# A change to a kernel

A Trainium2 kernel in Tile for eight cores. Each change is traced through the code before it is run; then its result is given, and at the end why.

## The inputs

From the reference program:

~~~python
kernel_name = 'mk_perceiver_d1_seqx_r2_49ff15'
~~~

The reference program's inputs, by name, type and shape, before any split over the cores:

~~~text
x: bfloat16 [1, 512, 512]
ctx_768: bfloat16 [1, 8192, 384]
L0_xattn_Wq: bfloat16 [512, 1024]
L0_xattn_Wk: bfloat16 [384, 1024]
L0_xattn_Wv: bfloat16 [384, 1024]
L0_xattn_Wo: bfloat16 [1024, 512]
L0_xattn_bo: bfloat16 [512]
L0_attn_Wq: bfloat16 [512, 512]
L0_attn_Wk: bfloat16 [512, 512]
L0_attn_Wv: bfloat16 [512, 512]
L0_attn_Wo: bfloat16 [512, 512]
L0_ffn_router_w: bfloat16 [512, 8]
L0_ffn_w_in: bfloat16 [8, 512, 512]
L0_ffn_b_in: bfloat16 [8, 512]
L0_ffn_w_out: bfloat16 [8, 512, 512]
L0_ffn_b_out: bfloat16 [8, 512]
~~~

## The kernel

This version passes the check below. Lines that stand in the diff are not repeated here, as marked.

~~~python
import math
import ml_dtypes
import numpy as np
import concourse.bass as bass
import concourse.tile as tile
from concourse import mybir
BF = mybir.dt.bfloat16
F32 = mybir.dt.float32
ACT = mybir.ActivationFunctionType
ALU = mybir.AluOpType
GROUPS = [list(range(8))]
NC = 8
EPS = 1e-5
BIG = 3.0e38
def input_shard_spec():
    ax = ("core_a", "core_b", "hbm")
    return {
        "x": (None, ax, None),
        "ctx_768": (None, ax, None),
        "L0_attn_Wq": (ax, None),
        "L0_attn_Wk": (ax, None),
        "L0_attn_Wv": (ax, None),
        "L0_attn_Wo": (ax, None),
    }
def _tables():
    bf = ml_dtypes.bfloat16
    cst = np.zeros((128, 272), np.float32)
    cst[:, 0:128] = np.eye(128)
    for r in range(8):
        for xx in range(16):
            cst[16 * r + xx, 128 + xx] = 1.0
    cst[:, 144:272] = 1.0
    inv = (1.0 / 10000.0 ** (np.arange(0, 32, 2, dtype=np.float32) / np.float32(32))).astype(np.float32)
    pos = np.arange(512, dtype=np.float32)
    fr = np.outer(pos, inv).astype(np.float32)
    cos, sin = np.cos(fr), np.sin(fr)
    rope = np.zeros((8, 128, 4, 64), np.float32)
    sc = -1.0 / math.sqrt(32.0)
    for d in range(128):
        j = d % 32
        f = j % 16
        sg = -1.0 if j < 16 else 1.0
        for r in range(8):
            p = slice(64 * r, 64 * r + 64)
            rope[r, d, 0] = cos[p, f]
            rope[r, d, 1] = sg * sin[p, f]
            rope[r, d, 2] = cos[p, f] * sc
            rope[r, d, 3] = sg * sin[p, f] * sc
    mask = np.zeros((8, 128, 4, 8, 16), np.float32)
    t, r, xx = np.meshgrid(np.arange(4), np.arange(8), np.arange(16), indexing="ij")
    tok = 64 * r + 16 * t + xx
    for c in range(8):
        for i in range(128):
            mask[c, i] = np.where(tok > 64 * c + i % 64, BIG, 0.0)
    return cst.astype(bf), rope.reshape(8, 128, 256), mask.reshape(8, 128, 512).astype(bf)
class Kernel:
    def __init__(self, tc, ins, outs):
        self.tc, self.nc, self.ins, self.outs = tc, tc.nc, ins, outs
    def load(self):
        nc, sp, ins = self.nc, self.sp, self.ins
        cst, rope, mask = _tables()
# ... lines 62 to 163 stand in the diff
            (recv,) = cc.sems
            inc = cc.remote_dma_broadcast_einops(dst, src, remote_sem=recv, **kw)
# ... lines 166 to 172 stand in the diff
        for g in range(2):
            for c in range(4):
                o = (4 * g + c) * 128
                nc.tensor.transpose(ps[:, o : o + 128], self.aw[:, g, 128 * c : 128 * c + 128], self.ident)
        nc.vector.tensor_copy(wt[:, 0].rearrange("p c o -> p (c o)"), ps[:, 0:512])
        nc.vector.tensor_copy(wt[:, 2].rearrange("p c o -> p (c o)"), ps[:, 512:1024])
        sv = wt[:, 0].rearrange("p c (h u j) -> p (c h) u j", u=2, j=16)
# ... lines 180 to 197 stand in the diff
        nc = self.nc
# ... lines 199 to 341 stand in the diff
        self.x2 = sp.tile([64, 512], F32, tag="xb", name="x2")
# ... lines 343 to 352 stand in the diff
        nc.vector.tensor_scalar(nm[:], top[:, 0:1], -1.0, None, ALU.mult)
        ex = sp.tile([64, 8], F32, name="ex")
        es = sp.tile([64, 1], F32, name="es")
        nc.scalar.activation(out=ex[:], in_=lg[0:64, 0:8], func=ACT.Exp, bias=nm[:], accum_out=es[:])
        mk = sp.tile([64, 8], F32, name="mk")
        nc.vector.scalar_tensor_tensor(out=mk[:], in0=lg[0:64, 0:8], scalar=top[:, 1:2], in1=ex[:], op0=ALU.is_ge, op1=ALU.mult)
        er = sp.tile([64, 1], F32, name="er")
# ... lines 360 to 391 stand in the diff
                e = 2 * b + u
# ... lines 393 to 405 stand in the diff
            self.load()
# ... lines 407 to 413 stand in the diff
def kernel(tc: tile.TileContext, ins: dict, outs: list) -> None:
    Kernel(tc, ins, outs).run()
~~~

## The check

Each version is built for the chip and then run in the instruction-level simulator with its race detector on. The run must end, and the outputs must be finite and agree with the reference within bounds. A version can fail by a data race, a semaphore race, a deadlock, NaN or inf, wrong values, a read of memory that it has not written, or a refusal by the build. The simulator fills memory that was never written with NaN and refuses most reads of bytes that still belong to an earlier tile. Tile gives a tile its slot at its first write; tiles of one tag take their slots in the order in which the code first writes them, while other ready work may be reordered; a deadlock over slots is found when the kernel is built. The race detector takes semaphore waits and drains, with what follows from them, as order. Queue order serves between TensorE's matmuls and transposes, except in the row-tile case below; on another engine it does not order a compute instruction's write after an earlier compute instruction's read, whatever the distance. It also counts as data races, when nothing orders them, two engines on one PSUM bank and 32-partition quadrant, reads included; two matmuls from different row tiles of one tiling mode into one bank and quadrant; and two Pool instructions in which different Q7 cores both read or both write the same 16 partitions, the cores being counted from each operand's start partition. A wait on an engine's compute instruction covers its earlier compute instructions. Most reads of SBUF or PSUM bytes last written under another tensor's name are refused, padding included.

## Change 1, to the kernel above

~~~diff
--- before.py
+++ after.py
@@ -62,102 +62,136 @@
         cst_d = nc.inline_tensor(cst, name="cst_tab")
         rope_d = nc.inline_tensor(rope, name="rope_tab")
         mask_d = nc.inline_tensor(mask, name="mask_tab")
-        S = nc.sync
+        S, A = nc.sync, nc.scalar
+        pid = nc.sync.partition_id()
         self.x0 = sp.tile([64, 512], BF, name="x0")
         S.dma_start(out=self.x0[:], in_=ins["x"][0])
         self.cst = sp.tile([128, 272], BF, name="cst")
-        nc.scalar.dma_start(out=self.cst[:], in_=cst_d[:, :])
+        A.dma_start(out=self.cst[:], in_=cst_d[:, :])
         self.ctx = [sp.tile([128, 4, 384], BF, tag="cx", name=f"ctx{i}", bufs=2) for i in range(2)]
         cv = ins["ctx_768"][0].rearrange("(k p) c -> p k c", p=128)
-        for i in range(2):
-            S.dma_start(out=self.ctx[i][:], in_=cv[:, 4 * i : 4 * i + 4, :])
+        wqv = ins["L0_xattn_Wq"][:, :].rearrange("(c p) n -> p c n", p=128)
+        wkv = ins["L0_xattn_Wk"][:, :].rearrange("(c p) n -> p c n", p=128)
+        wvv = ins["L0_xattn_Wv"][:, :].rearrange("(c p) n -> p c n", p=128)
         self.wq = sp.tile([128, 4, 1024], BF, tag="wq", name="wq")
-        nc.scalar.dma_start(out=self.wq[:], in_=ins["L0_xattn_Wq"][:, :].rearrange("(c p) n -> p c n", p=128))
-        self.wk = sp.tile([128, 3, 1024], BF, name="wk")
-        S.dma_start(out=self.wk[:], in_=ins["L0_xattn_Wk"][:, :].rearrange("(c p) n -> p c n", p=128))
-        self.wv = sp.tile([128, 3, 1024], BF, name="wv")
-        S.dma_start(out=self.wv[:], in_=ins["L0_xattn_Wv"][:, :].rearrange("(c p) n -> p c n", p=128))
+        self.wk = [sp.tile([128, 3, n], BF, name=f"wk{n}") for n in (256, 768)]
+        self.wv = [sp.tile([128, 3, n], BF, name=f"wv{n}") for n in (256, 768)]
+        S.dma_start(out=self.ctx[0][:], in_=cv[:, 0:4, :])
+        A.dma_start(out=self.wk[0][:], in_=wkv[:, :, 0:256])
+        S.dma_start(out=self.ctx[1][:], in_=cv[:, 4:8, :])
+        A.dma_start(out=self.wq[:, :, 0:512], in_=wqv[:, :, 0:512])
+        S.dma_start(out=self.wv[0][:], in_=wvv[:, :, 0:256])
+        A.dma_start(out=self.wq[:, :, 512:1024], in_=wqv[:, :, 512:1024])
+        S.dma_start(out=self.wk[1][:], in_=wkv[:, :, 256:1024])
+        S.dma_start(out=self.wv[1][:], in_=wvv[:, :, 256:1024])
         self.aw = sp.tile([128, 2, 512], BF, name="aw")
         for k, n in enumerate(("Wq", "Wk", "Wv", "Wo")):
             S.dma_start(out=self.aw[64 * (k % 2) : 64 * (k % 2) + 64, k // 2, :], in_=ins[f"L0_attn_{n}"][:, :])
-        self.bo = sp.tile([64, 512], BF, name="bo")
+        self.bo = sp.tile([64, 512], BF, tag="xn", name="bo")
         S.dma_start(out=self.bo[:], in_=ins["L0_xattn_bo"][:].unsqueeze(0).to_broadcast([64, 512]))
-        self.wo = sp.tile([128, 8, 512], BF, name="wo")
-        S.dma_start(out=self.wo[:], in_=ins["L0_xattn_Wo"][:, :].rearrange("(c p) n -> p c n", p=128))
-        pid = nc.sync.partition_id()
         self.rope = sp.tile([128, 4, 64], F32, name="rope")
         S.dma_start(out=self.rope[:].rearrange("p a b -> p (a b)"), in_=rope_d[bass.ds(pid, 1), :, :].rearrange("o p f -> (o p) f"))
         self.mask = sp.tile([128, 512], BF, name="mask")
         S.dma_start(out=self.mask[:], in_=mask_d[bass.ds(pid, 1), :, :].rearrange("o p f -> (o p) f"))
-        self.wr = sp.tile([128, 4, 8], BF, name="wr")
-        S.dma_start(out=self.wr[:], in_=ins["L0_ffn_router_w"][:, :].rearrange("(c p) n -> p c n", p=128))
-        self.bin = sp.tile([8, 512], BF, name="bin")
-        S.dma_start(out=self.bin[:], in_=ins["L0_ffn_b_in"][:, :])
-        self.bout = sp.tile([8, 512], BF, name="bout")
-        S.dma_start(out=self.bout[:], in_=ins["L0_ffn_b_out"][:, :])
-        self.win, self.wout = [], []
-        for e in range(8):
-            w = sp.tile([128, 4, 512], BF, name=f"win{e}")
-            S.dma_start(out=w[:], in_=ins["L0_ffn_w_in"][e].rearrange("(c p) n -> p c n", p=128))
-            self.win.append(w)
-        for e in range(8):
-            w = sp.tile([128, 4, 512], BF, name=f"wout{e}")
-            S.dma_start(out=w[:], in_=ins["L0_ffn_w_out"][e].rearrange("(c p) n -> p c n", p=128))
-            self.wout.append(w)
+        self.wrb = sp.tile([128, 4, 8], BF, name="wrb")
+        S.dma_start(out=self.wrb[:], in_=ins["L0_ffn_router_w"][:, :].rearrange("(c p) n -> p c n", p=128))
+        self.bin = sp.tile([128, 512], BF, name="bin")
+        nc.gpsimd.memset(self.bin[:], 0.0)
+        S.dma_start(out=self.bin[0:8, :], in_=ins["L0_ffn_b_in"][:, :])
+        self.bout = sp.tile([128, 512], BF, name="bout")
+        nc.gpsimd.memset(self.bout[:], 0.0)
+        S.dma_start(out=self.bout[0:8, :], in_=ins["L0_ffn_b_out"][:, :])
+        self.wo = sp.tile([128, 8, 512], BF, name="wo")
+        self.win = [sp.tile([128, 4, 512], BF, name=f"win{e}") for e in range(8)]
+        self.wout = [sp.tile([128, 4, 512], BF, name=f"wout{e}") for e in range(8)]
+        wov = ins["L0_xattn_Wo"][:, :].rearrange("(c p) n -> p c n", p=128)
+        self.bulk = [(self.wo[:, 0:4, :], wov[:, 0:4, :]), (self.wo[:, 4:8, :], wov[:, 4:8, :])]
+        self.bulk += [(self.win[e][:], ins["L0_ffn_w_in"][e].rearrange("(c p) n -> p c n", p=128)) for e in range(8)]
+        self.bulk += [(self.wout[e][:], ins["L0_ffn_w_out"][e].rearrange("(c p) n -> p c n", p=128)) for e in range(8)]
         self.ident = self.cst[:, 0:128]
         self.sel = self.cst[:, 128:144]
-        self.ones = self.cst[:, 144:272]
         self.mhalf = sp.tile([128, 1], F32, name="mhalf")
         nc.gpsimd.memset(self.mhalf[:], -0.5)
+        self.id32 = sp.tile([64, 64], F32, name="id32")
+        nc.gpsimd.tensor_copy(self.id32[:], self.cst[0:64, 0:64])
+        self.wr = sp.tile([128, 4, 8], F32, name="wr")
+        nc.gpsimd.tensor_copy(self.wr[:], self.wrb[:])
+    def load_bulk(self, behind):
+        if not self.bulk:
+            return
+        dst, src = self.bulk.pop(0)
+        d = self.nc.sync.dma_start(out=dst, in_=src)
+        self.after(d, behind)
+    def after(self, late, early):
+        self.tc.add_manual_dep(late.ins, early.ins.name, mybir.DependencyInfo(mybir.DependencyClass.Sync, mybir.DependencyReason.DATA), reason="paced load")
+    def wcol(self, w, c, j):
+        return w[0][:, c, 128 * j : 128 * j + 128] if j < 2 else w[1][:, c, 128 * j - 256 : 128 * j - 128]
     def kvbank(self, dt=F32):
-        return self.pp.tile([128, 512 if dt is F32 else 1024], dt, tag="kv", name="kvb", bufs=2)
+        return self.pp.tile([128, 512 if dt is F32 else 1024], dt, tag="kv", name="kvb", bufs=1)
     def sbank(self):
-        return self.pp.tile([128, 2, 512], F32, tag="s", name="sb", bufs=2)
-    def obank(self, a):
-        return self.pp.tile([128, 512], F32, tag=f"o{a}", name=f"ob{a}", bufs=1)
-    def layernorm(self, src, tag):
+        return self.pp.tile([128, 2, 512], F32, tag="s", name="sb", bufs=3)
+    def obank(self):
+        return self.pp.tile([128, 512], F32, tag="o", name="ob", bufs=1)
+    def warm(self, n, cols=512):
+        if n:
+            d = self.sbank()
+            for _ in range(n):
+                self.nc.tensor.matmul(d[:, 0, 0:cols], lhsT=self.wo[:, 0, 0:128], rhs=self.wo[:, 1, 0:cols], start=True, stop=True)
+    def layernorm(self, src, tag, fp32=False, bank=None, fill=0):
         nc, sp = self.nc, self.sp
         st = sp.tile([64, 6], F32, name=f"st{tag}")
         nc.vector.bn_stats(out=st[:], in_=src)
         mv = sp.tile([64, 2], F32, name=f"mv{tag}")
         nc.vector.bn_aggr(out=mv[:], in_=st[:])
         ve = sp.tile([64, 1], F32, name=f"ve{tag}")
-        nc.gpsimd.tensor_scalar(ve[:], mv[:, 1:2], EPS, None, ALU.add)
+        nc.vector.tensor_scalar(ve[:], mv[:, 1:2], EPS, None, ALU.add)
         rs = sp.tile([64, 1], F32, name=f"rs{tag}")
         nc.gpsimd.tensor_tensor(rs[:], ve[:], self.mhalf[0:64, :], op=ALU.pow)
-        xn = sp.tile([64, 512], BF, tag="xn", name="xn")
+        dt = F32 if fp32 else BF
+        xn = sp.tile([64, 512], dt, tag="xf" if fp32 else "xn", name=f"xn{tag}")
         nc.vector.tensor_scalar(xn[:], src, mv[:, 0:1], rs[:], ALU.subtract, ALU.mult)
-        ps = self.kvbank(BF)
+        if fill:
+            self.warm(fill)
+        ps = self.kvbank(dt)
+        ident = self.id32[:] if fp32 else self.ident[0:64, 0:64]
         for c in range(4):
-            nc.tensor.transpose(ps[:, 64 * c : 64 * c + 64], xn[:, 128 * c : 128 * c + 128], self.ident[0:64, 0:64])
+            nc.tensor.transpose(ps[:, 64 * c : 64 * c + 64], xn[:, 128 * c : 128 * c + 128], ident)
         xt = sp.tile([128, 4, 64], BF, name=f"xt{tag}")
         nc.vector.tensor_copy(xt[:].rearrange("p c t -> p (c t)"), ps[:, 0:256])
-        return xt
+        if not fp32:
+            return xt
+        x32 = sp.tile([128, 4, 64], F32, name=f"x32{tag}")
+        nc.scalar.copy(x32[:].rearrange("p c t -> p (c t)"), ps[:, 0:256])
+        return xt, x32
     def front(self):
         nc, sp = self.nc, self.sp
-        xt = self.layernorm(self.x0[:], "a")
-        ps = self.kvbank()
-        for d in range(8):
-            for c in range(4):
-                nc.tensor.matmul(ps[:, 64 * d : 64 * d + 64], lhsT=self.wq[:, c, 128 * d : 128 * d + 128], rhs=xt[:, c, :], start=c == 0, stop=c == 3)
-        qm = sp.tile([128, 512], BF, name="qm")
-        nc.vector.tensor_copy(qm[:], ps[:])
-        self.qall = sp.tile([128, 8, 512], BF, name="qall")
-        self.allgather(self.qall[:], qm[:])
         self.xb = sp.tile([64, 512], F32, tag="xb", name="xb")
         nc.gpsimd.tensor_tensor(self.xb[:], self.x0[:], self.bo[:], op=ALU.add)
+        xt = self.layernorm(self.x0[:], "a")
+        self.qall = []
+        ps = self.sbank()
+        for h in range(2):
+            for d in range(4):
+                for c in range(4):
+                    nc.tensor.matmul(ps[:, h, 64 * d : 64 * d + 64], lhsT=self.wq[:, c, 512 * h + 128 * d : 512 * h + 128 * d + 128], rhs=xt[:, c, :], start=c == 0, stop=c == 3)
+            qm = sp.tile([128, 256], BF, name=f"qm{h}")
+            nc.vector.tensor_copy(qm[:], ps[:, h, 0:256])
+            qa = sp.tile([128, 8, 256], BF, name=f"qall{h}")
+            self.allgather(qa[:], qm[:])
+            self.qall.append(qa)
     def ctx_transpose(self):
         nc, sp = self.nc, self.sp
         self.ctxT = [sp.tile([128, 3, 512], BF, name=f"ctxT{i}") for i in range(2)]
         for i in range(2):
+            ps = self.sbank()[:].rearrange("p a n -> p (a n)").bitcast(BF)
             for c in range(3):
-                ps = self.kvbank(BF)
                 for k in range(4):
-                    nc.tensor.transpose(ps[:, 128 * k : 128 * k + 128], self.ctx[i][:, k, 128 * c : 128 * c + 128], self.ident)
+                    o = 512 * c + 128 * k
+                    nc.tensor.transpose(ps[:, o : o + 128], self.ctx[i][:, k, 128 * c : 128 * c + 128], self.ident)
                 if c % 2 == 0:
-                    nc.vector.tensor_copy(self.ctxT[i][:, c, :], ps[:, 0:512])
+                    nc.vector.tensor_copy(self.ctxT[i][:, c, :], ps[:, 512 * c : 512 * c + 512])
                 else:
-                    nc.scalar.copy(self.ctxT[i][:, c, :], ps[:, 0:512])
+                    nc.scalar.copy(self.ctxT[i][:, c, :], ps[:, 512 * c : 512 * c + 512])
     def exchange(self, dst, src, **kw):
         tc = self.tc
         with tc.collective(replica_groups=GROUPS, shared_outs=[dst], sems=1) as cc:
@@ -166,7 +200,7 @@
             cc.wait_inc(recv, inc, acquire=[dst])
     def allgather(self, dst, src):
         self.exchange(dst, src, repeat="R p f -> S p R f")
-    def weights_exchange(self):
+    def weights_exchange(self, cc):
         nc, sp = self.nc, self.sp
         wt = sp.tile([128, 3, 4, 128], BF, name="wt")
         ps = self.kvbank(BF)
@@ -180,18 +214,16 @@
         dv = wt[:, 1].rearrange("p c (h u j) -> p (c h) u j", u=2, j=16)
         nc.gpsimd.tensor_copy(dv[:, :, 0, :], sv[:, :, 1, :])
         nc.gpsimd.tensor_copy(dv[:, :, 1, :], sv[:, :, 0, :])
-        self.wt = sp.tile([128, 3, 4, 2, 512], BF, name="wtall")
         dv = self.wt[:].rearrange("p g c w (r o) -> p (g c w) r o", r=8)
         sv = wt[:].rearrange("p g c (w o) -> p (g c w) o", w=2)
-        with self.tc.collective(replica_groups=GROUPS, shared_outs=[self.wt[:]], sems=2) as cc:
-            for h in range(2):
-                inc = cc.remote_dma_broadcast_einops(dv[:, 12 * h : 12 * h + 12], sv[:, 12 * h : 12 * h + 12], remote_sem=cc.sems[h], repeat="R p m o -> S p m R o")
-                cc.wait_inc(cc.sems[h], inc, acquire=[self.wt[:]])
+        for h in range(2):
+            inc = cc.remote_dma_broadcast_einops(dv[:, 12 * h : 12 * h + 12], sv[:, 12 * h : 12 * h + 12], remote_sem=cc.sems[8 + h], repeat="R p m o -> S p m R o")
+            cc.wait_inc(cc.sems[8 + h], inc, acquire=[self.wt[:]])
     def proj_k(self, j, i):
         nc = self.nc
         ps = self.kvbank()
         for c in range(3):
-            nc.tensor.matmul(ps[:], lhsT=self.wk[:, c, 128 * j : 128 * j + 128], rhs=self.ctxT[i][:, c, :], start=c == 0, stop=c == 2)
+            nc.tensor.matmul(ps[:], lhsT=self.wcol(self.wk, c, j), rhs=self.ctxT[i][:, c, :], start=c == 0, stop=c == 2)
         self.KT[j, i] = self.sp.tile([128, 512], BF, tag=f"KT{i}", name=f"KT{i}", bufs=2)
         nc.vector.tensor_copy(self.KT[j, i][:], ps[:])
     def proj_v(self, j, i):
@@ -199,143 +231,197 @@
         ps = self.kvbank()
         for k in range(4):
             for c in range(3):
-                nc.tensor.matmul(ps[:, 128 * k : 128 * k + 128], lhsT=self.ctxT[i][:, c, 128 * k : 128 * k + 128], rhs=self.wv[:, c, 128 * j : 128 * j + 128], start=c == 0, stop=c == 2)
+                nc.tensor.matmul(ps[:, 128 * k : 128 * k + 128], lhsT=self.ctxT[i][:, c, 128 * k : 128 * k + 128], rhs=self.wcol(self.wv, c, j), start=c == 0, stop=c == 2)
         self.V[j, i] = self.sp.tile([128, 4, 2, 65], BF, tag=f"V{i}", name=f"V{i}", bufs=2)
         nc.gpsimd.memset(self.V[j, i][:, :, :, 64:65], 1.0)
         nc.vector.tensor_copy(self.V[j, i][:, :, :, 0:64], ps[:].rearrange("p (k a d) -> p k a d", k=4, a=2))
     def alloc_kv(self):
-        nc, sp = self.nc, self.sp
+        sp = self.sp
         self.KT, self.V = {}, {}
-        self.recv = [sp.tile([128, 4, 130], BF, name=f"recv{j}") for j in range(8)]
+        self.recv = [sp.tile([128, 4, 256], BF, name=f"recv{j}") for j in range(8)]
+        self.wt = sp.tile([128, 3, 4, 2, 512], BF, name="wtall")
         self.OT = [sp.tile([128, 64], BF, name=f"OT{j}") for j in range(8)]
-        self.rinv = sp.tile([128, 8, 64], F32, name="rinv")
-    def scores(self, j, k):
-        nc = self.nc
+    def qk(self, u):
+        nc = self.nc
+        j, hq, kp = u // 8, (u // 4) % 2, u % 4
         s = self.sbank()
-        for a in range(2):
-            p = slice(64 * a, 64 * a + 64)
-            q = self.qall[p, :, 64 * j : 64 * j + 64].rearrange("p r (t x) -> p t r x", t=4)
-            nc.tensor.matmul(s[:, a, :], lhsT=self.KT[j, k // 4][p, 128 * (k % 4) : 128 * (k % 4) + 128], rhs=q, start=True, stop=True)
-        P = self.sp.tile([128, 2, 512], BF, tag="P", name="P", bufs=3)
-        nc.scalar.activation(out=P[:], in_=s[:], func=ACT.Exp, scale=0.125)
-        return P
-    def pv(self, j, k, P, O):
-        nc = self.nc
-        for a in range(2):
+        for i in range(2):
+            k = 2 * kp + i
+            for a in range(2):
+                p = slice(64 * a, 64 * a + 64)
+                q = self.qall[j // 4][p, :, 64 * (j % 4) + 32 * hq : 64 * (j % 4) + 32 * hq + 32].rearrange("p r (t x) -> p t r x", t=2)
+                nc.tensor.matmul(s[:, a, 256 * i : 256 * i + 256], lhsT=self.KT[j, k // 4][p, 128 * (k % 4) : 128 * (k % 4) + 128], rhs=q, start=True, stop=True)
+        P = self.sp.tile([128, 2, 512], BF, tag="P", name="P", bufs=4)
+        self.exps[u] = nc.scalar.activation(out=P[:], in_=s[:], func=ACT.Exp, scale=0.125)
+        self.P[u] = P
+    def pv(self, u, cc):
+        nc = self.nc
+        j, hq, kp = u // 8, (u // 4) % 2, u % 4
+        if kp == 0:
+            self.O = self.obank()
+        P, O = self.P.pop(u), self.O
+        for i in range(2):
+            k = 2 * kp + i
+            for a in range(2):
+                for t in range(2):
+                    o = 65 * (2 * t + a)
+                    nc.tensor.matmul(O[:, o : o + 65], lhsT=P[:, a, 256 * i + 128 * t : 256 * i + 128 * t + 128], rhs=self.V[j, k // 4][:, k % 4, a, :], start=(k == 0 and a == 0 and t == 0), stop=(k == 7), skip_group_check=True)
+        if kp == 3:
+            if hq == 0:
+                self.osb = self.sp.tile([128, 4, 4, 64], BF, tag="osb", name="osb", bufs=2)
+            osb = self.osb
+            ov = O[:, 0:260].rearrange("p (t a f) -> p t a f", t=2, a=2)
+            nc.vector.tensor_copy(osb[:, 2 * hq : 2 * hq + 2, 0:2, :], ov[:, :, :, 0:64])
+            nc.vector.tensor_copy(osb[:, 2 * hq : 2 * hq + 2, 2:4, :], ov[:, :, :, 64:65].to_broadcast([128, 2, 2, 64]))
+            if hq == 1:
+                inc = cc.remote_dma_broadcast_einops(self.recv[j][:], osb[:].rearrange("p t a f -> p t (a f)"), remote_sem=cc.sems[j], rearrange="R (S p) t f -> S (R p) t f")
+                cc.wait_inc(cc.sems[j], inc, acquire=[self.recv[j][:]])
+    def combine(self, j):
+        nc = self.nc
+        ps = self.kvbank()
+        r = self.recv[j]
+        for g in (1, 0):
             for t in range(4):
-                nc.tensor.matmul(O[a][:, 65 * t : 65 * t + 65], lhsT=P[:, a, 128 * t : 128 * t + 128], rhs=self.V[j, k // 4][:, k % 4, a, :], start=(k == 0 and t == 0), stop=(k == 7), skip_group_check=True)
-    def send_o(self, j, O, cc):
-        nc = self.nc
-        osb = self.sp.tile([128, 4, 130], BF, tag="osb", name="osb", bufs=3)
-        for a in range(2):
-            nc.vector.tensor_copy(osb[:, :, 64 * a : 64 * a + 64], O[a][:, 0:260].rearrange("p (t f) -> p t f", t=4)[:, :, 0:64])
-            nc.vector.tensor_copy(osb[:, :, 128 + a : 129 + a], O[a][:, 0:260].rearrange("p (t f) -> p t f", t=4)[:, :, 64:65])
-        inc = cc.remote_dma_broadcast_einops(self.recv[j][:], osb[:], remote_sem=cc.sems[j], rearrange="R (S p) t f -> S (R p) t f")
-        cc.wait_inc(cc.sems[j], inc, acquire=[self.recv[j][:]])
-    def combine(self, j):
-        nc = self.nc
-        ps = self.kvbank()
-        r = self.recv[j][:]
-        for t in range(4):
-            for a in range(2):
-                nc.tensor.matmul(ps[64 * a : 64 * a + 64, 64 + 16 * t : 80 + 16 * t], lhsT=r[:, t, 128 + a : 129 + a].to_broadcast([128, 64]), rhs=self.sel, start=True, stop=True)
-        for t in range(4):
-            nc.tensor.matmul(ps[:, 16 * t : 16 * t + 16], lhsT=r[:, t, 0:128], rhs=self.sel, start=True, stop=True)
-        nc.vector.reciprocal(self.rinv[:, j, :], ps[:, 64:128])
-        nc.vector.tensor_tensor(self.OT[j][:], ps[:, 0:64], self.rinv[:, j, :], op=ALU.mult)
+                nc.tensor.matmul(ps[:, 64 * g + 16 * t : 64 * g + 16 * t + 16], lhsT=r[:, t, 128 * g : 128 * g + 128], rhs=self.sel, start=True, stop=True)
+        rinv = self.sp.tile([128, 64], F32, tag="rinv", name="rinv", bufs=2)
+        if True:
+            cb = self.sp.tile([128, 128], F32, tag="comb", name="comb", bufs=2)
+            nc.vector.tensor_copy(cb[:], ps[:, 0:128])
+            nc.vector.reciprocal(rinv[:], cb[:, 64:128])
+            nc.vector.tensor_tensor(self.OT[j][:], cb[:, 0:64], rinv[:], op=ALU.mult)
     def cross(self):
         nc, tc = self.nc, self.tc
+        self.exps, self.P = {}, {}
         for i in range(2):
             self.proj_k(0, i)
+        for i in range(2):
             self.proj_v(0, i)
-        with tc.collective(replica_groups=GROUPS, shared_outs=[r[:] for r in self.recv], sems=8) as cc:
-            prev = None
-            for j in range(8):
-                O = [self.obank(a) for a in range(2)]
-                for k in range(8):
-                    P = self.scores(j, k)
-                    if prev is not None:
-                        self.pv(*prev)
-                        if prev[1] == 7:
-                            self.send_o(prev[0], prev[3], cc)
-                    prev = (j, k, P, O)
-                    if j < 7 and k in (1, 2, 3, 4):
-                        (self.proj_k if k < 3 else self.proj_v)(j + 1, (k + 1) % 2)
-                    if j > 0 and k == 6:
+        with tc.collective(replica_groups=GROUPS, shared_outs=[r[:] for r in self.recv] + [self.wt[:]], sems=10) as cc:
+            with tc.manual_schedule(engines={mybir.EngineType.PE}):
+                self.qk(0)
+                for s in range(32):
+                    j, r = s // 4, s % 4
+                    for u in (2 * s + 1, 2 * s + 2):
+                        if u < 64:
+                            self.qk(u)
+                    if r == 2 and j > 0:
                         self.combine(j - 1)
-                if j == 7:
-                    self.wops = self.kvbank()
-                    for m in range(7):
-                        self.wo_mm(m)
-            self.pv(*prev)
-            self.send_o(prev[0], prev[3], cc)
-        self.combine(7)
+                    if s > 0:
+                        self.pv(2 * s - 1, cc)
+                    if j < 7:
+                        (self.proj_k if r < 2 else self.proj_v)(j + 1, r % 2)
+                    elif r == 3:
+                        self.wops = self.kvbank()
+                        for m in range(7):
+                            self.wo_mm(m)
+                    self.pv(2 * s, cc)
+                    if s == 5:
+                        self.weights_exchange(cc)
+                    if s >= 2:
+                        self.load_bulk(self.exps[2 * s])
+                self.pv(63, cc)
+        self.combine7()
+    def combine7(self):
+        nc = self.nc
+        ps = self.obank()
+        r = self.recv[7]
+        for g in (1, 0):
+            for t in range(4):
+                nc.tensor.matmul(ps[:, 64 * g + 16 * t : 64 * g + 16 * t + 16], lhsT=r[:, t, 128 * g : 128 * g + 128], rhs=self.sel, start=True, stop=True)
+        rinv = self.sp.tile([128, 64], F32, tag="rinv", name="rinv", bufs=2)
+        nc.vector.reciprocal(rinv[:], ps[:, 64:128])
+        nc.vector.tensor_tensor(self.OT[7][:], ps[:, 0:64], rinv[:], op=ALU.mult)
         self.wo_mm(7)
         self.x1 = self.sp.tile([64, 512], F32, tag="x1", name="x1")
         nc.vector.tensor_tensor(self.x1[:], self.wops[0:64, :], self.xb[:], op=ALU.add)
     def wo_mm(self, m):
         self.nc.tensor.matmul(self.wops[0:64, :], lhsT=self.OT[m][:], rhs=self.wo[:, m, :], start=m == 0, stop=m == 7)
     def self_attn(self):
-        nc, sp = self.nc, self.sp
-        xt = self.layernorm(self.x1[:], "b")
+        nc, sp, tc = self.nc, self.sp, self.tc
+        xt = self.layernorm(self.x1[:], "b", fill=8)
         wt = self.wt
         qk = sp.tile([128, 2, 4, 64], BF, name="qk")
-        for u in (1, 0):
-            ps = self.kvbank()
+        kall = sp.tile([128, 8, 256], BF, tag="cx", name="kall", bufs=2)
+        vall = sp.tile([128, 4, 512], BF, tag="cx", name="vall", bufs=2)
+        def proj(u):
+            s = self.sbank()
+            t = sp.tile([128, 2, 4, 64], F32, tag="rt", name="rt")
             for g in range(2):
                 for d in range(4):
                     for c in range(4):
-                        nc.tensor.matmul(ps[:, 256 * g + 64 * d : 256 * g + 64 * d + 64], lhsT=wt[:, g, c, u, 128 * d : 128 * d + 128], rhs=xt[:, c, :], start=c == 0, stop=c == 3)
-            t = sp.tile([128, 2, 4, 64], F32, tag="rt", name="rt")
-            for g in range(2):
+                        nc.tensor.matmul(s[:, g, 64 * d : 64 * d + 64], lhsT=wt[:, g, c, u, 128 * d : 128 * d + 128], rhs=xt[:, c, :], start=c == 0, stop=c == 3)
                 tab = self.rope[:, (2 if u == 0 else 0) + g, :].unsqueeze(1).to_broadcast([128, 4, 64])
-                nc.vector.tensor_tensor(t[:, g], ps[:, 256 * g : 256 * g + 256].rearrange("p (c i) -> p c i", c=4), tab, op=ALU.mult)
+                nc.vector.tensor_tensor(t[:, g], s[:, g, 0:256].rearrange("p (c i) -> p c i", c=4), tab, op=ALU.mult)
             nc.vector.tensor_tensor(qk[:, u], t[:, 0], t[:, 1], op=ALU.add)
-            if u == 1:
-                kall = sp.tile([128, 8, 256], BF, tag="cx", name="kall", bufs=2)
-                self.allgather(kall[:], qk[:, 1].rearrange("p c i -> p (c i)"))
+        proj(1)
+        self.allgather(kall[:], qk[:, 1].rearrange("p c i -> p (c i)"))
         ps = self.kvbank()
         for c in range(4):
             nc.tensor.matmul(ps[0:64, :], lhsT=xt[:, c, :], rhs=wt[:, 2, c, 0, :], start=c == 0, stop=c == 3)
         vs = sp.tile([64, 512], BF, name="vs")
         nc.scalar.copy(vs[:], ps[0:64, :])
-        vall = sp.tile([128, 4, 512], BF, tag="cx", name="vall", bufs=2)
         self.exchange(vall[:], vs[:], repeat="R (t x) f -> S (R x) t f", sizes={"t": 4})
-        OT, OL = self.obank(0), self.obank(1)
-        n = 0
-        for a in range(4):
-            s = self.sbank()
+        proj(0)
+        OT = self.obank()
+        L = sp.tile([128, 8], F32, name="L")
+        S, PT = {}, {}
+        def score(a):
+            S[a] = s = self.sbank()
             p = slice(32 * a, 32 * a + 32)
             for cc in range(2):
                 for u in range(2):
                     c = 2 * cc + u
                     kk = kall[p, :, 64 * c : 64 * c + 64].rearrange("p r (t x) -> p t r x", t=4)
                     nc.tensor.matmul(s[64 * u : 64 * u + 64, cc, :], lhsT=qk[p, 0, c, :], rhs=kk, start=True, stop=True)
-            for cc in range(2):
-                m = sp.tile([128, 1], F32, tag="am", name="am", bufs=4)
-                nc.vector.tensor_tensor_reduce(out=s[:, cc, :], in0=s[:, cc, :], in1=self.mask[:], scale=1.0, scalar=BIG, op0=ALU.add, op1=ALU.min, accum_out=m[:])
-                P = sp.tile([128, 512], BF, tag="AP", name="AP", bufs=3)
-                nc.scalar.activation(out=P[:], in_=s[:, cc, :], func=ACT.Exp, scale=-1.0, bias=m[:])
-                pt = self.kvbank(BF)
+        def soft(n):
+            a, cc = n // 2, n % 2
+            s = S[a]
+            m = sp.tile([128, 1], F32, tag="am", name="am", bufs=4)
+            nc.vector.tensor_tensor_reduce(out=s[:, cc, :], in0=s[:, cc, :], in1=self.mask[:], scale=1.0, scalar=BIG, op0=ALU.add, op1=ALU.min, accum_out=m[:])
+            P = sp.tile([128, 512], BF, tag="P", name="AP", bufs=4)
+            nc.scalar.activation(out=P[:], in_=s[:, cc, :], func=ACT.Exp, scale=-1.0, bias=m[:], accum_out=L[:, n : n + 1])
+            r = sp.tile([128, 1], F32, tag="ar", name="ar", bufs=4)
+            nc.vector.reciprocal(r[:], L[:, n : n + 1])
+            P2 = sp.tile([128, 512], BF, tag="AP2", name="AP2", bufs=2)
+            nc.vector.tensor_scalar(P2[:], P[:], r[:], None, ALU.mult)
+            pt = s[:, cc, :].bitcast(BF)
+            for t in range(4):
+                nc.tensor.transpose(pt[:, 128 * t : 128 * t + 128], P2[:, 128 * t : 128 * t + 128], self.ident)
+            PT[n] = sp.tile([128, 512], BF, tag="APT", name="APT", bufs=3)
+            if n % 2:
+                nc.vector.tensor_copy(PT[n][:], pt[:, 0:512])
+            else:
+                nc.scalar.copy(PT[n][:], pt[:, 0:512])
+        def pv(n):
+            a, cc = n // 2, n % 2
+            p = slice(32 * a, 32 * a + 32)
+            for u in range(2):
+                c = 2 * cc + u
+                h = 4 * c + a
                 for t in range(4):
-                    nc.tensor.transpose(pt[:, 128 * t : 128 * t + 128], P[:, 128 * t : 128 * t + 128], self.ident)
-                PT = sp.tile([128, 4, 128], BF, tag="PT", name="PT", bufs=3)
-                if n % 2:
-                    nc.vector.tensor_copy(PT[:].rearrange("p t q -> p (t q)"), pt[:, 0:512])
-                else:
-                    nc.scalar.copy(PT[:].rearrange("p t q -> p (t q)"), pt[:, 0:512])
-                n += 1
-                for u in range(2):
-                    c = 2 * cc + u
-                    h = 4 * c + a
-                    for t in range(4):
-                        nc.tensor.matmul(OT[p, 64 * c : 64 * c + 64], lhsT=vall[:, t, 32 * h : 32 * h + 32], rhs=PT[:, t, 64 * u : 64 * u + 64], start=t == 0, stop=t == 3)
-                    for t in range(4):
-                        nc.tensor.matmul(OL[p, 64 * c : 64 * c + 64], lhsT=self.ones[:, 0:32], rhs=PT[:, t, 64 * u : 64 * u + 64], start=t == 0, stop=t == 3)
-        rl = sp.tile([128, 256], F32, name="rl")
-        nc.vector.reciprocal(rl[:], OL[:, 0:256])
+                    nc.tensor.matmul(OT[p, 64 * c : 64 * c + 64], lhsT=vall[:, t, 32 * h : 32 * h + 32], rhs=PT[n][:, 128 * t + 64 * u : 128 * t + 64 * u + 64], start=t == 0, stop=t == 3)
+        with tc.manual_schedule(engines={mybir.EngineType.PE}):
+            for a in range(3):
+                score(a)
+            soft(0)
+            soft(1)
+            score(3)
+            soft(2)
+            soft(3)
+            pv(0)
+            pv(1)
+            soft(4)
+            soft(5)
+            pv(2)
+            pv(3)
+            soft(6)
+            soft(7)
+            pv(4)
+            pv(5)
+            pv(6)
+            pv(7)
         on = sp.tile([128, 4, 64], BF, name="on")
-        nc.vector.tensor_tensor(on[:].rearrange("p c i -> p (c i)"), OT[:, 0:256], rl[:], op=ALU.mult)
+        nc.vector.tensor_copy(on[:].rearrange("p c i -> p (c i)"), OT[:, 0:256])
         ps = self.kvbank()
         for c in range(4):
             nc.tensor.matmul(ps[0:64, :], lhsT=on[:, c, :], rhs=wt[:, 2, c, 1, :], start=c == 0, stop=c == 3)
@@ -343,10 +429,13 @@
         nc.vector.tensor_tensor(self.x2[:], ps[0:64, :], self.x1[:], op=ALU.add)
     def moe(self):
         nc, sp = self.nc, self.sp
-        xt = self.layernorm(self.x2[:], "c")
+        xt, x32 = self.layernorm(self.x2[:], "c", fp32=True, fill=8)
+        H = []
+        for b in range(2):
+            H.append(self.expert_in(b, xt))
         lg = self.kvbank()
         for c in range(4):
-            nc.tensor.matmul(lg[0:64, 0:8], lhsT=xt[:, c, :], rhs=self.wr[:, c, :], start=c == 0, stop=c == 3)
+            nc.tensor.matmul(lg[0:64, 0:8], lhsT=x32[:, c, :], rhs=self.wr[:, c, :], start=c == 0, stop=c == 3)
         top = sp.tile([64, 8], F32, name="top")
         nc.vector.max(out=top[:], in_=lg[0:64, 0:8])
         nm = sp.tile([64, 1], F32, name="nm")
@@ -360,32 +449,20 @@
         nc.vector.reciprocal(er[:], es[:])
         gate = sp.tile([64, 8], BF, name="gate")
         nc.vector.tensor_scalar(gate[:], mk[:], er[:], None, ALU.mult)
-        G = self.kvbank()
+        G = self.obank()
         for e in range(8):
             nc.tensor.matmul(G[:, 64 * e : 64 * e + 64], lhsT=gate[:, e : e + 1].to_broadcast([64, 128]), rhs=self.ident[0:64, 0:64], start=True, stop=True)
         Gs = sp.tile([128, 8, 64], BF, name="Gs")
         nc.vector.tensor_copy(Gs[:].rearrange("p e i -> p (e i)"), G[:])
         gt = self.kvbank()
         nc.tensor.matmul(gt[0:8, 0:64], lhsT=gate[:], rhs=self.ident[0:64, 0:64], start=True, stop=True)
-        gts = sp.tile([8, 64], BF, name="gts")
-        nc.vector.tensor_copy(gts[:], gt[0:8, 0:64])
-        Y = self.obank(0)
-        hgs = []
-        for b in range(4):
-            H = self.sbank()
-            for u in range(2):
-                e = 2 * b + u
-                for d in range(4):
-                    o = H[:, 0, 256 * u + 64 * d : 256 * u + 64 * d + 64]
-                    nc.tensor.matmul(o, lhsT=self.bin[:, 128 * d : 128 * d + 128], rhs=self.ident[0:8, e : e + 1].to_broadcast([8, 64]), start=True, stop=False)
-                    for c in range(4):
-                        nc.tensor.matmul(o, lhsT=self.win[e][:, c, 128 * d : 128 * d + 128], rhs=xt[:, c, :], start=False, stop=c == 3)
-            hg = sp.tile([128, 2, 4, 64], BF, tag="hg", name="hg", bufs=2)
-            nc.scalar.activation(out=hg[:].rearrange("p e d i -> p (e d i)"), in_=H[:, 0, :], func=ACT.Gelu_apprx_tanh)
-            hh = sp.tile([128, 2, 4, 64], BF, name=f"hh{b}")
-            for u in range(2):
-                nc.vector.tensor_tensor(hh[:, u], hg[:, u], Gs[:, 2 * b + u, :].unsqueeze(1).to_broadcast([128, 4, 64]), op=ALU.mult)
-            hgs.append(hh)
+        gts = sp.tile([128, 64], BF, name="gts")
+        nc.gpsimd.memset(gts[:], 0.0)
+        nc.vector.tensor_copy(gts[0:8, :], gt[0:8, 0:64])
+        hgs = [self.expert_act(0, H[0], Gs), self.expert_act(1, H[1], Gs)]
+        for b in (2, 3):
+            hgs.append(self.expert_act(b, self.expert_in(b, xt), Gs))
+        Y = self.obank()
         nc.tensor.matmul(Y[0:64, :], lhsT=gts[:], rhs=self.bout[:], start=True, stop=False)
         for b in range(4):
             for u in range(2):
@@ -393,13 +470,32 @@
                 for d in range(4):
                     h = d % 2
                     nc.tensor.matmul(Y[64 * h : 64 * h + 64, :], lhsT=hgs[b][:, u, d, :], rhs=self.wout[e][:, d, :], start=(h == 1 and e == 0 and d == 1), stop=(e == 7 and d >= 2))
+        ob = sp.tile([64, 512], BF, name="ob")
         t1 = sp.tile([64, 512], F32, tag="x1", name="t1")
         nc.vector.tensor_tensor(t1[:], Y[0:64, :], self.x2[:], op=ALU.add)
-        ob = sp.tile([64, 512], BF, name="ob")
         nc.vector.tensor_tensor(ob[:], Y[64:128, :], t1[:], op=ALU.add)
         oall = sp.tile([64, 8, 512], BF, tag="wq", name="oall")
         self.allgather(oall[:], ob[:])
         nc.sync.dma_start(out=self.outs[0][0].rearrange("(r p) f -> p r f", r=8), in_=oall[:])
+    def expert_in(self, b, xt):
+        nc = self.nc
+        H = self.sbank()
+        for u in range(2):
+            e = 2 * b + u
+            for d in range(4):
+                o = H[:, 0, 256 * u + 64 * d : 256 * u + 64 * d + 64]
+                nc.tensor.matmul(o, lhsT=self.bin[:, 128 * d : 128 * d + 128], rhs=self.ident[:, e : e + 1].to_broadcast([128, 64]), start=True, stop=False)
+                for c in range(4):
+                    nc.tensor.matmul(o, lhsT=self.win[e][:, c, 128 * d : 128 * d + 128], rhs=xt[:, c, :], start=False, stop=c == 3)
+        return H
+    def expert_act(self, b, H, Gs):
+        nc, sp = self.nc, self.sp
+        hg = sp.tile([128, 2, 4, 64], BF, tag="hg", name="hg", bufs=2)
+        nc.scalar.activation(out=hg[:].rearrange("p e d i -> p (e d i)"), in_=H[:, 0, :], func=ACT.Gelu_apprx_tanh)
+        hh = sp.tile([128, 2, 4, 64], BF, tag="P", name="hh", bufs=4)
+        for u in range(2):
+            nc.vector.tensor_tensor(hh[:, u], hg[:, u], Gs[:, 2 * b + u, :].unsqueeze(1).to_broadcast([128, 4, 64]), op=ALU.mult)
+        return hh
     def run(self):
         tc = self.tc
         with tc.sbuf_pool(name="sb", bufs=1) as self.sp, tc.psum_pool(name="ps", bufs=1) as self.pp:
@@ -407,7 +503,6 @@
             self.alloc_kv()
             self.front()
             self.ctx_transpose()
-            self.weights_exchange()
             self.cross()
             self.self_attn()
             self.moe()
~~~

### Trace

1. Hunks in order.
 - `load`: `wk` and `wv` split into 256 and 768 columns, DMAs paced over SP and ACT, `bo` under tag `xn`, `bin`/`bout` padded to 128 rows, `wo`/`win`/`wout` queued in `bulk`, new `id32`, `wr` in fp32.
 - Helpers: `load_bulk`, `after`, `wcol`, `warm`. PSUM tags become `kv` 1, `s` 3, `o` 1.
 - `layernorm` gains an fp32 form. `front` makes two half allgathers. `ctx_transpose` uses one `s` tile for each `i`.
 - `weights_exchange` moves into the cross collective, semaphores 8 and 9.
 - Cross: units `u` 0..63, `recv` 256 wide, PE in manual order.
 - Self attention: normalised P, transposes back into the score bank, manual PE order.
 - MoE: fp32 router, `expert_in`, `expert_act`, `hh` under tag `P`.

2. PSUM space. `kv` takes 1 bank, `s` takes 3 × 2 = 6, `o` takes 1. The total is exactly 8 banks.

3. Split weights. For j=0 and 1 `wcol` reads `w[0]` columns 0..255. For j=2 it reads `w[1]` 0..127, for j=7 640..767. The loads `0:256` and `256:1024` match. The names `wk256`, `wk768`, `wv256`, `wv768` give separate slots, as `recv{j}` does.

4. Does `xna` take the slot of `bo` too early? `bo` is written in `load`; its only read, `self.xb[:]`, is now issued before `layernorm(self.x0[:], "a")`. Tile releases `bo` after that read, so the tag order is satisfiable.

5. `front`. d=0..3 of half h fills columns `64*d` of bank h; `qall[h]` is [128, 8, 256]. Unit u reads `qall[j // 4]` at `64*(j%4)+32*hq`. Token = 32hq+16t+x, so for j=5, hq=1 columns 96..127 of `qall[1]` are read, which is right. Each accumulation group finishes before the next start flag clears its bank.

6. `qk` and `pv`. `s[:, a, 256*i...]` puts row tile 64a into bank a, so row tiles never share a bank. Column 256i+128t+16r+x in P meets `lhsT=P[:, a, 256*i+128*t...]`. O has four groups of 65 columns with a single start at k=0, a=0, t=0; the Trainium skill's PSUM page says other columns then find clear bits and overwrite, later adding. That is correct.

7. Slots in the manual PE order. First trip: qk(0), qk(1), qk(2), pv(0), three P slots. Next trip: P3 takes the fourth slot, P4 takes P0's, whose reader pv(0) is earlier on PE. Then P5 and P6 take P1 and P2, read by pv(1) and pv(2). Middle: qk(8) occurs at s=3, after `proj_k(1, 0)` and `proj_k(1, 1)` at s=0 and 1. pv(8) is at s=4, after `proj_v` at s=2 and 3. `KT[2]` and `V[2]` replace j=0, whose last pv(7) was issued at s=4 before those projections. No cycle.

8. One `kv` and one `o` bank. At r=2 `combine` is copied to `cb` before `proj_v` writes. At s=31, after combine(6) at s=30, `wops` takes `kv` and keeps it to `x1`; `combine7` uses `obank`, so it does not need `kv`. Each O is drained into `osb` before the next kp=0. Does combine block on peers? combine(j-1) at s=4j+2 waits for data sent after pv(8j-1) at s=4j, which every core issues first.

9. Combine arithmetic. `osb` holds values in 0..127 and broadcast denominators in 128..255; g=1 fills ps 64..127 and g=0 fills 0..63, summed over senders by `sel`. The quotient lands in `OT[j]` as (head, feature) × token. All operands are 128-partition and legal.

10. Weights exchange. `sems=10` covers 0..7 and 8..9, each raised once, and `self.wt[:]` is in `shared_outs`. It runs at s=5, with first reads in `self_attn`. Lines inside it are left out of the diff, but only the `cc` argument, the allocation of `self.wt` (moved to `alloc_kv`), the semaphore arguments and the collective change.

11. Paced loads. `exps[2*s]` exists at each call; 18 items are popped at s=2..19. The dependency points at an earlier ACT instruction, so no cycle arises. `wo` is filled before s=31, under Tile's own dependency.

12. Self attention slots. Scores 0..2 hold all three `s` tiles; score(3) comes after soft(0) and soft(1), whose copies free S[0]. `APT` has 3 slots: PT3 waits for pv(0), but soft(3)'s transposes write `s`, so PE reaches pv(0). PT7 waits for pv(4) likewise. The bf16 transposes overwrite the score bank after the exp has read it, in the same tile, unit step, aligned pairs. `OT` now needs no denominator because P2 is scaled by 1/L per query partition.

13. MoE. `x32`, `wr` and `id32` are fp32 with matching dtype. Bias: lhsT `bin` of 128 rows, rows 8..127 zeroed by memset, selected by `ident[:, e:e+1]`; `gts` is zeroed too. H0, H1 and the warm tile need three `s` tiles at most. Four `hh` fit four P slots. G releases `o` through `Gs` before Y.

14. Pool instructions all start at partition 0 and touch no PSUM, so the cores keep their own partitions.

15. SBUF bytes. Loads, constants and weights: `cx` 8192 (kall sets the size), `wq` 8192, `wk`+`wv` 12288, experts 65536, `wo` 8192, the rest about 9200, giving 111616. Activations: `wtall` 24576, `recv` 16384, P 8192, qall 8192, ctxT 6144, KT+V 8256, others about 33400, giving 105152. With small tiles the sum is about 217600, against 229376 active. The Trainium skill's SBUF page takes off 16 KiB for SWDGE descriptor scratch, leaving about 212992, which the sum would exceed by some 4.6 KB. Whether this build reserves that scratch is not in the printed lines; the printed `dma_start` calls are issued from SP and ACT. This stays open.

16. Weighing. No race, slot cycle, unwritten read or wrong index was found. The riskiest new access is the transpose into `s[:, cc, :].bitcast(BF)`, closed by the exp that reads the same tile first. The one substantial danger is a refusal for SBUF space, if the scratch is reserved. The forecast is a pass, with that reservation.

Verdict before the run: it passes the check (chance of passing: 62 in 100).

### Result

The version was refused by the build.

~~~text
ValueError: Not enough space for pool "sb" with 212.625 kb per partition, max_allocated=0 in MemoryType.SB. There was 207.8740234375 kb per partition left
Pool allocated at kernel.py:544
~~~

## Trying a fix

Step 15 left this open. Its total is the message's 212.625 kb, 217728 bytes, against 207.8740234375 kb left: about 4865 bytes too many. `AP2`, `hg` and `xf`, tags the change leaves separate, can take dead `KT0`, `KT1` and `rt` slots, saving 6144 bytes without dropping a buffer.

~~~diff
--- before.py
+++ after.py
@@ -149,5 +149,5 @@
         nc.gpsimd.tensor_tensor(rs[:], ve[:], self.mhalf[0:64, :], op=ALU.pow)
         dt = F32 if fp32 else BF
-        xn = sp.tile([64, 512], dt, tag="xf" if fp32 else "xn", name=f"xn{tag}")
+        xn = sp.tile([64, 512], dt, tag="rt" if fp32 else "xn", name=f"xn{tag}")
         nc.vector.tensor_scalar(xn[:], src, mv[:, 0:1], rs[:], ALU.subtract, ALU.mult)
         if fill:
@@ -383,5 +383,5 @@
             r = sp.tile([128, 1], F32, tag="ar", name="ar", bufs=4)
             nc.vector.reciprocal(r[:], L[:, n : n + 1])
-            P2 = sp.tile([128, 512], BF, tag="AP2", name="AP2", bufs=2)
+            P2 = sp.tile([128, 512], BF, tag="KT0", name="AP2", bufs=2)
             nc.vector.tensor_scalar(P2[:], P[:], r[:], None, ALU.mult)
             pt = s[:, cc, :].bitcast(BF)
@@ -491,5 +491,5 @@
     def expert_act(self, b, H, Gs):
         nc, sp = self.nc, self.sp
-        hg = sp.tile([128, 2, 4, 64], BF, tag="hg", name="hg", bufs=2)
+        hg = sp.tile([128, 2, 4, 64], BF, tag="KT1", name="hg", bufs=2)
         nc.scalar.activation(out=hg[:].rearrange("p e d i -> p (e d i)"), in_=H[:, 0, :], func=ACT.Gelu_apprx_tanh)
         hh = sp.tile([128, 2, 4, 64], BF, tag="P", name="hh", bufs=4)
~~~

Each of the three pairs has equal slot sizes and buffer counts, so the pool falls to 211584 bytes, 206.625 kb, about 1.25 kb under the limit. The last `KT` reads are the scores of the cross attention, and the last `rt` read is in `proj(0)`; all come earlier in the code than the new writes, so no slot cycle arises. The new risk is small. A fault hidden behind the refusal, in the collective or the manual TensorE order, weighs more. Chance of passing: 70 in 100.

The patched version passed the check.

The pass confirms that the shortage of space was the only fault the check finds, and that the three shared tags bring no slot cycle. The patched version was not run on a chip. The patch cures the fault: the pool fits by arithmetic with 1279 bytes to spare. It keeps every part of the change and every buffer count. Each new tenant depends through its data on the old one's last use, so no overlap is given up. No hunk was tested alone.

## Why change 1 failed

Without `offset=`, every distinct tag of a pool keeps its own slots while the pool is open, here for the whole kernel. The Trainium skill's SBUF page takes 16 KiB of scratch off the 224 KiB active. Before the change, `recv` was `[128, 4, 130]`, 1056 bytes a tile with padding. At `[128, 4, 256]` the eight tiles take 7936 bytes more, which alone is larger than the excess.

On a chip. The build refuses this version, so no program exists and nothing reaches a chip.

The trace in hindsight. Step 15 reached the cause and set it aside. Its total, "about 217600", is within 128 bytes of the sum refused, and its limit, "about 212992", is within 129 bytes of the real one. It then wrote "Whether this build reserves that scratch is not in the printed lines" and "This stays open", on the ground that the printed `dma_start` calls are issued from SP and ACT. The SBUF page makes no such exception: its accounting for trn2 subtracts the 16 KiB without condition. Step 16 turned an excess of 4.6 KB into a mere reservation and forecast a pass.

The subtotals are right. With each slot padded to a multiple of 32 bytes, the rest rounded to "about 9200" is 9216, and the others rounded to "about 33400" are 33408. The 28 slots of small tiles add 896 bytes, and the padding of the four `V` slots from 1040 to 1056 adds 64, which closes the sum exactly.

To carry over. When a change widens or adds SBUF tiles in a pool where each tag keeps its own slot, add the tags in bytes and hold the sum against 224 − 16 ≈ 208 KiB on trn2, with no credit for DMAs that are not issued from GpSimd.
